# A change to a kernel

A Trainium2 kernel in raw Bass for eight cores. Each change is traced through the code before it is run; then its result is given, and at the end why.

## The inputs

From the reference program:

~~~python
kernel_name = 'mk_adj_resnorm_d2_adj_r2_579776'
_drawn_inputs = setup_inputs
def setup_inputs(seed: int=0):
    np.random.seed(seed)
    _w = jnp.asarray
    def _rec_inputs():
        import jax
        import jax.numpy as jnp
        _gk = jax.random.key(seed)
        x = 7.22e-05 + 1 * jax.random.normal(jax.random.fold_in(_gk, 1), (8, 1024, 256), jnp.float32)
        _w = (1.0 + jnp.arange(1024, dtype=jnp.float32)) ** (-0.5)
        _w = _w / _w.mean()
        _pij = jnp.clip(0.0078125 * _w[:, None] * _w[None, :], 0.0, 1.0)
        _a = jax.random.uniform(jax.random.fold_in(_gk, 2), (8, 1024, 1024)) < _pij
        _a = jnp.logical_or(_a, jnp.swapaxes(_a, -1, -2))
        _a = jnp.logical_or(_a, jnp.eye(1024, dtype=bool))
        _af = _a.astype(jnp.float32)
        _af = _af * jax.random.uniform(jax.random.fold_in(_gk, 3), (8, 1024, 1024), jnp.float32, 0.05, 1)
        adj = _af
        return (x, adj)
    x, adj = _rec_inputs()
    def _L0_gnn_setup():
        import jax, jax.numpy as jnp
        import numpy as np
        key = jax.random.key(seed)
        k1, k2, k3 = jax.random.split(key, 3)
        B, N, F, D = (8, 1024, 256, 256)
        x = jax.random.normal(k1, (B, N, F), dtype=jnp.float32)
        a = jax.random.uniform(k2, (B, N, N), dtype=jnp.float32)
        kernel = jax.random.normal(k3, (F, D), dtype=jnp.float32) * (1.0 / np.sqrt(F))
        return {'x': x, 'a': a, 'kernel': kernel}
    _L0_gnn_all = _L0_gnn_setup()
    _L0_gnn_in = {k: v for k, v in _L0_gnn_all.items() if k in ('kernel',)}
    del _L0_gnn_all
    def _L1_gnn_setup():
        import jax, jax.numpy as jnp
        import numpy as np
        EPS = 1e-06
        key = jax.random.key(seed)
        k1, k2, k3 = jax.random.split(key, 3)
        B, N, F, O = (8, 2048, 256, 256)
        x = jax.random.normal(k1, (B, N, F), dtype=jnp.float32)
        adj = jax.random.uniform(k2, (B, N, N), dtype=jnp.float32)
        W = jax.random.normal(k3, (O, 2 * F), dtype=jnp.float32) * (1.0 / np.sqrt(2 * F))
        return {'x': x, 'adj': adj, 'W': W}
    _L1_gnn_all = _L1_gnn_setup()
    _L1_gnn_in = {k: v for k, v in _L1_gnn_all.items() if k in ('W',)}
    del _L1_gnn_all
    return {'x': x, 'adj': adj, 'L0_gnn_kernel': _L0_gnn_in['kernel'], 'L1_gnn_W': _L1_gnn_in['W']}
def setup_inputs(seed=0):
    import zlib
    import numpy as np
    out = dict(_drawn_inputs(seed))
    spreads = {}
    factors = {}
    for name, (base, spread) in spreads.items():
        noise = np.random.default_rng([zlib.crc32(name.encode()), seed]).standard_normal(out[name].shape)
        drawn = base * np.exp(spread * noise) if base else spread * noise
        out[name] = jnp.asarray(drawn.astype(out[name].dtype))
    for name, factor in factors.items():
        out[name] = (out[name] * factor).astype(out[name].dtype)
    return out
~~~

## The kernel

This version passes the check below. Lines that stand in the diff are not repeated here, as marked.

~~~python
import concourse.bass as bass
from concourse import mybir
from contextlib import ExitStack
P = 128
def graph_layers(nc: bass.Bass, adjt: bass.AP, x: bass.AP, xt: bass.AP, k0: bass.AP, w1: bass.AP, out: bass.AP):
    fp32, fp16, bf16, u32 = mybir.dt.float32, mybir.dt.float16, mybir.dt.bfloat16, mybir.dt.uint32
    ALU = mybir.AluOpType
    ACT = mybir.ActivationFunctionType
    AX = mybir.AxisListType
    T = adjt.shape[0]
    F = x.shape[2]
    FT = F // P
    PIECES = xt.shape[0]
    PER = T // PIECES
    N = T * P
    LN_EPS = 1e-5
    DEG_EPS = 1e-6
    DOWN = 2.0 ** -13
    LEAST = 2.0 ** -20
    LEAST_Y = 2.0 ** -10
    EXPONENT = 0x7F800000
    X1_UP = 2.0 ** 11
    Z_DOWN = 2.0 ** -19
# ... lines 24 to 32 stand in the diff
            return ctx.enter_context(nc.sbuf_tensor(name, shape, dt))
        def ps(name):
            return ctx.enter_context(nc.psum_tensor(name, [P, 512], fp32))
        def sem(name):
            return ctx.enter_context(nc.semaphore(name))
        def sems(name, n):
            return [sem(f"{name}{i}") for i in range(n)]
# ... lines 40 to 46 stand in the diff
        x_in, x_up = sb("x_in", [P, T, F]), sb("x_up", [P, T, F])
# ... lines 48 to 54 stand in the diff
        x1t_h, x1t_l = sb("x1t_h", [P, T, FT, P], fp16), sb("x1t_l", [P, T, FT, P], fp16)
        u, v, pre1, res = sb("u", [P, T, F]), sb("v", [P, 2, F]), sb("pre1", [P, 2, F]), sb("res", [P, T, F])
        stats, moments = sb("stats", [P, 2, T, 6]), sb("moments", [P, 2, T, 2])
        last_stats = sb("last_stats", [P, 2, 6])
        std, rstd, less_mean = sb("std", [P, 2, T]), sb("rstd", [P, 2, T]), sb("less_mean", [P, T])
# ... lines 60 to 65 stand in the diff
        deg, deg_least, deg_q = sb("deg", [P, T]), sb("deg_least", [P, T]), sb("deg_q", [P, 1])
        deg_kept, deg_scaled, rdeg = sb("deg_kept", [P, T]), sb("deg_scaled", [P, T]), sb("rdeg", [P, T])
        agg_ps = [ps(f"agg_ps{i}") for i in range(3)]
        sum_ps = ps("sum_ps")
        tr_ps, uz_ps = [ps(f"tr_ps{i}") for i in range(2)], [ps(f"uz_ps{i}") for i in range(2)]
        y_banks = uz_ps + tr_ps
        k_ps, y_sum_ps, mask_ps = agg_ps[0], agg_ps[1], agg_ps[2]
        agg1_ps = [sum_ps, agg_ps[2], agg_ps[0], agg_ps[1]]
        LATE = len(agg1_ps)
        def pair(p):
            return slice(PER * p, PER * (p + 1))
        def y_pair(p):
            return y_banks[p][:].rearrange("p (t f) -> p t f", t=PER)
        def half(h):
            return slice(h * F // 2, (h + 1) * F // 2)
        def last_bank(h):
            return agg1_ps[(T - 1 + h) % LATE]
        def col(tile, c):
            return tile[:, c:c + 1]
        k_loaded, w_loaded, stored = sem("k_loaded"), sem("w_loaded"), sem("stored")
        xt_loaded, adj_loaded, x_loaded = sems("xt_loaded", PIECES), sems("adj_loaded", T), sems("x_loaded", 3)
        warm_ready, ident_zero, ident_ready, consts = sem("warm_ready"), sem("ident_zero"), sem("ident_ready"), sem("consts")
        k_mag_ready, k_top_done, k_top_ready, k_row_ready = sem("k_mag_ready"), sem("k_top_done"), sem("k_top_ready"), sem("k_row_ready")
        k_all_done, k_down_ready, y_sum_done, ys_ready = sem("k_all_done"), sem("k_down_ready"), sem("y_sum_done"), sem("ys_ready")
# ... lines 90 to 100 stand in the diff
        agg1_done, v_ready, pre1_ready, out_ready = sem("agg1_done"), sem("v_ready"), sem("pre1_ready"), sem("out_ready")
        stats_ready, moments_ready, std_ready, rstd_ready = (sems(n, 2) for n in ("stats_ready", "moments_ready", "std_ready", "rstd_ready"))
        X_PARTS = [(0, 2), (2, 4), (4, T)]
        X_PART_OF = [0, 0, 1, 1, 2, 2, 2, 2]
        STORES = [(0, T // 2), (T // 2, T - 2), (T - 2, T - 1), (T - 1, T)]
        block = ctx.enter_context(nc.Block())
        @block.sync
        def _(sp):
            def load_xt(p):
                sp.dma_start(xt_in[:, p], xt[p]).then_inc(xt_loaded[p], 16)
            def load_adj(i):
                sp.dma_start(adj_in[:, i], adjt[i]).then_inc(adj_loaded[i], 16)
            def load_x(part):
                first, end = X_PARTS[part]
                sp.dma_start(x_in[:, first:end], x[:, first:end]).then_inc(x_loaded[part], 16)
            sp.dma_start(k_in[:], k0).then_inc(k_loaded, 16)
            for p in range(PIECES):
                load_xt(p)
            load_adj(0)
            load_adj(1)
            load_x(0)
            load_adj(2)
            sp.dma_start(w_in[:], w1).then_inc(w_loaded, 16)
            load_adj(3)
            load_x(1)
            load_adj(4)
            load_adj(5)
            load_x(2)
            load_adj(6)
            load_adj(7)
            for first, end in STORES:
                sp.wait_ge(out_ready, end)
                sp.dma_start(out[:, first:end], res[:, first:end]).then_inc(stored, 16)
            sp.wait_ge(stored, 16 * len(STORES))
        @block.gpsimd
        def _(pool):
            nc.gpsimd.memset(ident[:], 0.0).then_inc(ident_zero, 1)
            pool.wait_ge(ident_zero, 1)
            nc.gpsimd.affine_select(out=ident[:], in_=ident[:], compare_op=ALU.not_equal, fill=1.0, base=0,
                                    pattern=[[-1, P]], channel_multiplier=1).then_inc(ident_ready, 1)
            nc.gpsimd.memset(ones_row[:], 1.0).then_inc(consts, 1)
            nc.gpsimd.memset(eps1[:], LN_EPS * X1_UP ** 2).then_inc(consts, 1)
            nc.gpsimd.memset(down[:], DOWN).then_inc(consts, 1)
            nc.gpsimd.memset(least[:], LEAST / P).then_inc(consts, 1)
# ... lines 145 to 180 stand in the diff
            def project_y(p):
                pe.wait_ge(xt_loaded[p], 16)
                for t in range(PER):
                    for k in range(FT):
                        last = nc.tensor.matmul(y_pair(p)[:, t], xt_in[:, p, k, t * P:(t + 1) * P], k_in[:, k],
                                                start=(k == 0), stop=(k == FT - 1))
                last.then_inc(y_done, 1)
            def sum_rows(i):
                pe.wait_ge(abs_ready, i // PER + 1)
                for k in range(FT):
                    last = nc.tensor.matmul(mask_ps[:, i:i + 1], xt_abs[:, i // PER, k, i % PER * P:(i % PER + 1) * P], ones[:, 0:1],
                                            start=(k == 0), stop=(k == FT - 1))
                last.then_inc(mask_done, 1)
# ... lines 194 to 229 stand in the diff
                last.then_inc(agg0_done, 1)
            def aggregate1(i, first=0, end=T):
# ... lines 232 to 240 stand in the diff
                for k in range(first, end):
                    if i < LATE:
                        pe.wait_ge(zl_ready, k + 1)
                    nc.tensor.matmul(bank[:, 0:F], adj_block(adj_h, i, k), z_h[:, k], start=(k == 0), stop=False)
                    nc.tensor.matmul(bank[:, 0:F], adj_block(adj_h, i, k), z_l[:, k], start=False, stop=False)
                    last = nc.tensor.matmul(bank[:, 0:F], adj_block(adj_l, i, k), z_h[:, k], start=False, stop=(k == T - 1))
                if end == T:
                    last.then_inc(agg1_done, 1)
            def aggregate1_last():
                i = T - 1
                for h in range(2):
                    bank = last_bank(h)[:, half(h)]
                    pe.wait_ge(v_ready, i + h - LATE + 1)
                    for k in range(T):
                        nc.tensor.matmul(bank, adj_block(adj_h, i, k), z_h[:, k, half(h)], start=(k == 0), stop=False)
                        nc.tensor.matmul(bank, adj_block(adj_h, i, k), z_l[:, k, half(h)], start=False, stop=False)
                        last = nc.tensor.matmul(bank, adj_block(adj_l, i, k), z_h[:, k, half(h)], start=False, stop=(k == T - 1))
                    last.then_inc(agg1_done, 1)
            def transpose_x1(i):
                pe.wait_ge(x1_ready, i + 1)
# ... lines 261 to 267 stand in the diff
            def project_uz(i):
                pe.wait_ge(x1tl_ready, i + 1)
                if i >= 2:
# ... lines 271 to 277 stand in the diff
                    nc.tensor.matmul(uz_ps[i % 2][:], x1t_l[:, i, k], w_h[:, k], start=False, stop=False)
                if i == 0:
                    pe.wait_ge(wl_ready, 1)
                for k in range(FT):
                    last = nc.tensor.matmul(uz_ps[i % 2][:], x1t_h[:, i, k], w_l[:, k], start=False, stop=(k == FT - 1))
                last.then_inc(uz_done, 1)
            pe.wait_ge(warm_ready, 1)
            for _ in range(WARM_UPS):
                nc.tensor.matmul(agg_ps[2][:, 0:2 * P], warm[:, 0:P], warm[:], start=True, stop=True)
            pe.wait_ge(k_loaded, 16)
            project_y(0)
            pe.wait_ge(ident_ready, 1)
# ... lines 290 to 296 stand in the diff
            pe.wait_ge(k_down_ready, 1)
            for p in range(PIECES):
                sum_x(p)
            nc.tensor.matmul(y_sum_ps[:, 0:1], down[:], least_y[:], start=False, stop=True).then_inc(y_sum_done, 1)
# ... lines 301 to 324 stand in the diff
                transpose_x1(i - 2)
                low_y_high(i)
            aggregate1(0, 0, 5)
            project_uz(T - 3)
            transpose_x1(T - 2)
            aggregate1(1, 0, 5)
            project_uz(T - 2)
            transpose_x1(T - 1)
# ... lines 333 to 342 stand in the diff
        @block.scalar
        def _(act):
            def abs_x(p):
                act.wait_ge(xt_loaded[p], 16)
                with nc.allow_low_precision("a bound from above that only sets a power of two"):
                    nc.scalar.activation(xt_abs[:, p], xt_in[:, p], ACT.Abs, accum_out=x_sums[:, p:p + 1]).then_inc(abs_ready, 1)
# ... lines 349 to 364 stand in the diff
                if layer == 0:
                    act.wait_ge(eps0_ready, i + 1)
                nc.scalar.activation(std[:, layer, i:i + 1], moments[:, layer, i, 1:2], ACT.Sqrt, bias=eps1[:] if layer else col(eps0, i),
                                     scale=1.0 if layer else 1.0 / X1_UP ** 2).then_inc(std_ready[layer], 1)
            def x1t_high(i):
                act.wait_ge(tr_done, i + 1)
                if i >= 2:
                    act.wait_ge(uz_done, i - 1)
                nc.scalar.activation(x1t_h[:, i].rearrange("p k m -> p (k m)"), tr_ps[i % 2][:, 0:F], ACT.Copy).then_inc(x1th_ready, 1)
            def take_z(i):
                act.wait_ge(uz_done, i + 1)
                nc.scalar.activation(z_h[:, i], uz_ps[i % 2][:, F:2 * F], ACT.Copy, scale=Z_DOWN).then_inc(zh_ready, 1)
            def take_u(i):
                if i == 0:
                    act.wait_ge(inv_w_ready, 1)
                act.wait_ge(zl_ready, i + 1)
                nc.scalar.activation(u[:, i], uz_ps[i % 2][:, 0:F], ACT.Copy, scale=inv_w[:]).then_inc(u_ready, 1)
            act.wait_ge(consts, 4)
            nc.scalar.activation(root_first[:], eps1[:], ACT.Sqrt)
            abs_x(0)
            abs_x(1)
# ... lines 386 to 406 stand in the diff
            take_z(T - 3)
            x1t_high(T - 2)
            take_u(T - 3)
            take_z(T - 2)
            x1t_high(T - 1)
            take_u(T - 2)
            take_z(T - 1)
            take_u(T - 1)
            for i in range(T):
# ... lines 416 to 448 stand in the diff
                dve.wait_ge(stats_ready[layer], T + 1 if halves else i + 1)
                nc.vector.bn_aggr(moments[:, layer, i], last_stats[:].rearrange("p h s -> p (h s)") if halves else stats[:, layer, i]).then_inc(moments_ready[layer], 1)
            def negate_mean(i):
                dve.wait_ge(moments_ready[0], i + 1)
                nc.vector.tensor_scalar(col(less_mean, i), moments[:, 0, i, 0:1], -1.0, None, ALU.mult).then_inc(less_ready, 1)
            def inverse_root(layer, i):
                dve.wait_ge(std_ready[layer], i + 1)
                nc.vector.reciprocal(rstd[:, layer, i:i + 1], std[:, layer, i:i + 1]).then_inc(rstd_ready[layer], 1)
            def norm1(i):
                dve.wait_ge(rstd_ready[1], i + 1)
# ... lines 459 to 464 stand in the diff
                nc.vector.tensor_tensor(x1t_l[:, i].rearrange("p k m -> p (k m)"), tr_ps[i % 2][:, 0:F],
                                        x1t_h[:, i].rearrange("p k m -> p (k m)"), ALU.subtract).then_inc(x1tl_ready, 1)
            def z_low(i):
# ... lines 468 to 482 stand in the diff
                dve.wait_ge(deg_step, 4)
                nc.vector.tensor_scalar(deg_scaled[:], deg[:], deg_q[:], None, ALU.mult).then_inc(deg_step, 1)
                dve.wait_ge(deg_step, 5)
                nc.vector.reciprocal(rdeg[:], deg_scaled[:]).then_inc(rdeg_ready, 1)
            def divide(i):
                if i == 0:
                    dve.wait_ge(rdeg_ready, 1)
                dve.wait_ge(u_ready, i + 1)
                dve.wait_ge(agg1_done, i + 1)
                nc.vector.scalar_tensor_tensor(v[:, i % 2], agg1_ps[i % LATE][:, 0:F], rdeg[:, i:i + 1], u[:, i],
                                               ALU.mult, ALU.add).then_inc(v_ready, 1)
            def residual(i):
                dve.wait_ge(v_ready, i + 1)
                nc.vector.scalar_tensor_tensor(pre1[:, i % 2], v[:, i % 2], 0.0, x1[:, i], ALU.max, ALU.add).then_inc(pre1_ready, 1)
            def divide_half(h):
                dve.wait_ge(u_ready, T)
                dve.wait_ge(agg1_done, T + h)
                nc.vector.scalar_tensor_tensor(v[:, (T - 1) % 2, half(h)], last_bank(h)[:, half(h)], rdeg[:, T - 1:T],
                                               u[:, T - 1, half(h)], ALU.mult, ALU.add).then_inc(v_ready, 1)
            def residual_half(h):
                dve.wait_ge(v_ready, T + h)
                nc.vector.scalar_tensor_tensor(pre1[:, (T - 1) % 2, half(h)], v[:, (T - 1) % 2, half(h)], 0.0, x1[:, T - 1, half(h)],
                                               ALU.max, ALU.add).then_inc(pre1_ready, 1)
            def sums_half(h):
                dve.wait_ge(pre1_ready, T + h)
                nc.vector.bn_stats(last_stats[:, h], pre1[:, (T - 1) % 2, half(h)]).then_inc(stats_ready[1], 1)
            nc.vector.memset(warm[:], 0.0).then_inc(warm_ready, 1)
            dve.wait_ge(k_loaded, 16)
            nc.vector.tensor_reduce(k_mag[:], k_in[:], AX.XY, ALU.max, apply_absolute_value=True).then_inc(k_mag_ready, 1)
            dve.wait_ge(k_top_done, 1)
            nc.vector.tensor_reduce(k_top[:], k_ps[0:1, 0:P], AX.X, ALU.max).then_inc(k_top_ready, 1)
            dve.wait_ge(k_top_ready, 1)
            dve.wait_ge(consts, 1)
# ... lines 516 to 554 stand in the diff
            norm0_first(T - 1)
            inverse_root(0, T - 1)
            z_low(T - 3)
            x1t_low(T - 2)
            inverse_degrees()
            z_low(T - 2)
            x1t_low(T - 1)
            z_low(T - 1)
            divide(0)
            residual(0)
            sums(1, 0)
            for i in range(1, T - 2):
                divide(i)
                variance(1, i - 1)
                residual(i)
                inverse_root(1, i - 1)
                sums(1, i)
                norm1(i - 1)
            i, last = T - 2, T - 1
            variance(1, i - 1)
            inverse_root(1, i - 1)
            norm1(i - 1)
            divide(i)
            residual(i)
            sums(1, i)
            divide_half(0)
            variance(1, i)
            residual_half(0)
            inverse_root(1, i)
            sums_half(0)
            divide_half(1)
            residual_half(1)
            sums_half(1)
            variance(1, last)
            norm1(i)
            inverse_root(1, last)
            norm1(last)
def kernel(x, adj, L0_gnn_kernel, L1_gnn_W):
    import numpy as np
    import concourse.bacc as bacc
    from concourse.bass_utils import run_bass_kernel_spmd
    x, adj, k0, w1 = (np.asarray(a) for a in (x, adj, L0_gnn_kernel, L1_gnn_W))
    B, N, F = x.shape
    T, FT = N // P, F // P
    PIECES = T // 2
    split = {
        "adjt": adj.reshape(B, T, P, T, P).transpose(0, 1, 4, 3, 2).reshape(B, T, P, T * P),
        "x": x.reshape(B, T, P, F).transpose(0, 2, 1, 3),
        "xt": x.reshape(B, PIECES, N // PIECES, FT, P).transpose(0, 1, 4, 3, 2),
    }
    shared = {
        "k0": k0.reshape(FT, P, F).transpose(1, 0, 2),
        "w1": w1.reshape(F, 2, FT, P).transpose(3, 2, 1, 0).reshape(P, FT, 2 * F),
    }
    split, shared = ({n: np.ascontiguousarray(a) for n, a in arrays.items()} for arrays in (split, shared))
    per_core = [{**{n: a[b] for n, a in split.items()}, **shared} for b in range(B)]
    nc = bacc.Bacc("TRN2", target_bir_lowering=False, num_devices=1)
    aps = {n: nc.dram_tensor(n, a.shape, mybir.dt.from_np(a.dtype), kind="ExternalInput").ap() for n, a in per_core[0].items()}
    out = nc.dram_tensor("out", (P, T, F), mybir.dt.float32, kind="ExternalOutput").ap()
    graph_layers(nc, aps["adjt"], aps["x"], aps["xt"], aps["k0"], aps["w1"], out)
    results = run_bass_kernel_spmd(nc, per_core, core_ids=list(range(B))).results
    return np.stack([r["out"].transpose(1, 0, 2).reshape(N, F) for r in results])
~~~

## The check

Each version is built for the chip and then run in the instruction-level simulator with its race detector on. The run must end, and the outputs must be finite and agree with the reference within bounds. A version can fail by a data race, a semaphore race, a deadlock, NaN or inf, wrong values, a read of memory that it has not written, or a refusal by the build. The simulator fills memory that was never written with NaN and refuses most reads of bytes that still belong to an earlier tile. The race detector takes semaphore waits and drains, with what follows from them, as order. Queue order serves between TensorE's matmuls and transposes, except in the row-tile case below; on another engine it does not order a compute instruction's write after an earlier compute instruction's read, whatever the distance. It also counts as data races, when nothing orders them, two engines on one PSUM bank and 32-partition quadrant, reads included; two matmuls from different row tiles of one tiling mode into one bank and quadrant; and two Pool instructions in which different Q7 cores both read or both write the same 16 partitions, the cores being counted from each operand's start partition. A wait on an engine's compute instruction covers its earlier compute instructions. Most reads of SBUF or PSUM bytes last written under another tensor's name are refused, padding included.

## Change 1, to the kernel above

~~~diff
--- before.py
+++ after.py
@@ -24,9 +24,7 @@
     MASKED = 2.0 ** 40
     WARM_UPS = 16
     assert T == 8 and PER == 2 and FT == 2
-    OF_ADJ, OF_W, COLUMNS = [0, 1, 2, 4, 5, 6, 7, 8], 3, 9
-    BATCHES = [(0, 1), (1, 1), (2, 1), (3, 2), (5, 1), (6, 1), (7, 1), (8, 1)]
-    WA3 = 3
+    OF_W, COLUMNS = T, T + 1
     ctx = ExitStack()
     with ctx:
         def sb(name, shape, dt=fp32):
@@ -40,7 +38,7 @@
         warm = sb("warm", [P, 2 * P], fp16)
         ident = sb("ident", [P, P])
         ones = sb("ones", [P, 1], bf16)
-        down, least, least_y = sb("down", [P, P], bf16), sb("least", [P, 2], bf16), sb("least_y", [P, 1], bf16)
+        down, least, least_y = sb("down", [P, P], bf16), sb("least", [P, 1], bf16), sb("least_y", [P, 1], bf16)
         ones_row = sb("ones_row", [1, P])
         k_in, w_in = sb("k_in", [P, FT, F]), sb("w_in", [P, FT, 2 * F])
         xt_in, xt_abs = sb("xt_in", [P, PIECES, FT, PER * P]), sb("xt_abs", [P, PIECES, FT, PER * P], bf16)
@@ -48,7 +46,7 @@
         adj_in = sb("adj_in", [P, T, N])
         adj_h, adj_l = sb("adj_h", [P, T, N], fp16), sb("adj_l", [P, T, N], fp16)
         w_h, w_l = sb("w_h", [P, FT, 2 * F], fp16), sb("w_l", [P, FT, 2 * F], fp16)
-        y = sb("y", [P, T, F])
+        y, rel0 = sb("y", [P, T, F + 2]), sb("rel0", [P, F])
         y_h, y_l = sb("y_h", [P, T, F + 2], fp16), sb("y_l", [P, T, F], fp16)
         z_h, z_l = sb("z_h", [P, T, F], fp16), sb("z_l", [P, T, F], fp16)
         pre0, x1 = sb("pre0", [P, T, F]), sb("x1", [P, T, F])
@@ -60,6 +58,7 @@
         eps1, root_first = sb("eps1", [P, 1]), sb("root_first", [P, 1])
         k_mag, k_top, k_row, k_down = sb("k_mag", [P, 1]), sb("k_top", [1, 1]), sb("k_row", [1, P]), sb("k_down", [P, P], bf16)
         x_sums, y_s, masked = sb("x_sums", [P, PIECES], bf16), sb("y_s", [P, 1]), sb("masked", [P, T])
+        kept0 = sb("kept0", [P, 1])
         mag = sb("mag", [P, COLUMNS], bf16)
         scale, inv_w = sb("scale", [P, COLUMNS]), sb("inv_w", [P, 1])
         up, eps0 = sb("up", [P, T]), sb("eps0", [P, T])
@@ -90,11 +89,12 @@
         yf_ready = sems("yf_ready", PIECES)
         abs_ready, mask_done, masked_ready = sem("abs_ready"), sem("mask_done"), sem("masked_ready")
         mag_ready, w_mag_ready = sems("mag_ready", T), sem("w_mag_ready")
-        sum_done, scale_ready = sems("sum_done", len(BATCHES)), sems("scale_ready", len(BATCHES))
+        sum_done, scale_ready = sems("sum_done", COLUMNS), sems("scale_ready", COLUMNS)
+        rel0_ready, kept0_ready = sem("rel0_ready"), sem("kept0_ready")
         up_ready, eps0_ready, xup_ready, inv_w_ready = sem("up_ready"), sem("eps0_ready"), sem("xup_ready"), sem("inv_w_ready")
         y_done, yh_ready, yl_ready = sem("y_done"), sem("yh_ready"), sem("yl_ready")
         adjh_ready, adjl_ready, wh_ready, wl_ready = sem("adjh_ready"), sem("adjl_ready"), sem("wh_ready"), sem("wl_ready")
-        agg0_done, pre0_ready, less_ready, x1_ready = sem("agg0_done"), sem("pre0_ready"), sem("less_ready"), sem("x1_ready")
+        agg0_done, pre0_first, pre0_ready, less_ready, x1_ready = sem("agg0_done"), sem("pre0_first"), sem("pre0_ready"), sem("less_ready"), sem("x1_ready")
         tr_done, x1th_ready, x1tl_ready = sem("tr_done"), sem("x1th_ready"), sem("x1tl_ready")
         uz_done, u_ready, zh_ready, zl_ready = sem("uz_done"), sem("u_ready"), sem("zh_ready"), sem("zl_ready")
         deg_kept_ready, deg_step, rdeg_ready = sem("deg_kept_ready"), sem("deg_step"), sem("rdeg_ready")
@@ -145,36 +145,36 @@
             nc.gpsimd.memset(least_y[:], LEAST_Y / P).then_inc(consts, 1)
             nc.gpsimd.memset(ones[:], 1.0).then_inc(consts, 1)
             nc.gpsimd.memset(y_h[:, :, F:F + 2], 1.0).then_inc(consts, 1)
-            def y_high(p):
-                pool.wait_ge(ys_ready, 1)
-                pool.wait_ge(yf_ready[p], 1)
-                nc.gpsimd.tensor_scalar(y_h[:, pair(p), 0:F], y[:, pair(p)], y_s[:], 1.0, ALU.mult, ALU.mult).then_inc(yh_ready, 1)
+            nc.gpsimd.memset(y[:, :, F:F + 2], 1.0).then_inc(consts, 1)
+            nc.gpsimd.memset(col(eps0, 0), LN_EPS / X1_UP ** 2).then_inc(eps0_ready, 1)
             def adj_high(i):
                 pool.wait_ge(scale_ready[i], 1)
-                nc.gpsimd.tensor_scalar(adj_h[:, i], adj_in[:, i], col(scale, OF_ADJ[i]), 1.0, ALU.mult, ALU.mult).then_inc(adjh_ready, 1)
-            def x_scaled(i):
-                nc.gpsimd.tensor_scalar(col(up, i), col(scale, OF_ADJ[i]), y_s[:], 1.0, ALU.mult, ALU.mult).then_inc(up_ready, 1)
-                pool.wait_ge(x_loaded[X_PART_OF[i]], 16)
-                pool.wait_ge(up_ready, i + 1)
-                nc.gpsimd.tensor_scalar(x_up[:, i], x_in[:, i], col(up, i), 1.0, ALU.mult, ALU.mult).then_inc(xup_ready, 1)
+                nc.gpsimd.tensor_scalar(adj_h[:, i], adj_in[:, i], col(scale, i), 1.0, ALU.mult, ALU.mult).then_inc(adjh_ready, 1)
+            def units(i):
+                nc.gpsimd.tensor_scalar(col(up, i), col(scale, i), y_s[:], 1.0, ALU.mult, ALU.mult).then_inc(up_ready, 1)
+                pool.wait_ge(up_ready, i)
                 nc.gpsimd.tensor_scalar(col(eps0, i), col(up, i), col(up, i), LN_EPS / X1_UP ** 2, ALU.mult, ALU.mult).then_inc(eps0_ready, 1)
+            def add_x_first():
+                pool.wait_ge(x_loaded[0], 16)
+                pool.wait_ge(rel0_ready, 1)
+                nc.gpsimd.tensor_tensor(pre0[:, 0], rel0[:], x_in[:, 0], ALU.add).then_inc(pre0_first, 1)
             def norm0(i):
                 pool.wait_ge(rstd_ready[0], i + 1)
                 pool.wait_ge(less_ready, i + 1)
                 nc.gpsimd.tensor_scalar(x1[:, i], pre0[:, i], col(less_mean, i), rstd[:, 0, i:i + 1], ALU.add, ALU.mult).then_inc(x1_ready, 1)
-            y_high(0)
-            y_high(1)
-            adj_high(0)
-            y_high(2)
-            y_high(3)
-            x_scaled(0)
+            pool.wait_ge(ys_ready, 1)
             adj_high(1)
-            x_scaled(1)
-            for i in range(2, T):
+            units(1)
+            add_x_first()
+            adj_high(2)
+            units(2)
+            norm0(0)
+            for i in range(3, T):
                 adj_high(i)
-                x_scaled(i)
+                units(i)
                 norm0(i - 2)
             norm0(T - 2)
+            adj_high(0)
             norm0(T - 1)
         @block.tensor
         def _(pe):
@@ -194,36 +194,44 @@
             def sum_x(p):
                 pe.wait_ge(abs_ready, p + 1)
                 nc.tensor.matmul(y_sum_ps[:, 0:1], k_down[:], x_sums[:, p:p + 1], start=(p == 0), stop=False)
-            def sum_magnitudes(b):
-                first, count = BATCHES[b]
-                pe.wait_ge(mag_ready[b], 1)
-                if b == WA3:
-                    pe.wait_ge(w_mag_ready, 1)
-                if b > 0:
-                    pe.wait_ge(scale_ready[b - 1], 1)
-                nc.tensor.matmul(sum_ps[:, first:first + count], down[:], mag[:, first:first + count], start=True, stop=False)
-                nc.tensor.matmul(sum_ps[:, first:first + count], down[:], least[:, 0:count], start=False, stop=True).then_inc(sum_done[b], 1)
+            def sum_magnitudes(c, ready, before=None):
+                pe.wait_ge(ready, 1)
+                if before is not None:
+                    pe.wait_ge(scale_ready[before], 1)
+                nc.tensor.matmul(col(sum_ps, c), down[:], col(mag, c), start=True, stop=False)
+                nc.tensor.matmul(col(sum_ps, c), down[:], least[:], start=False, stop=True).then_inc(sum_done[c], 1)
             def adj_block(part, i, k):
                 return part[:, i, k * P:(k + 1) * P]
-            def high_y_high(i, first=0, end=T):
+            def aggregate_plain(first, end):
                 if first == 0:
-                    pe.wait_ge(adjh_ready, i + 1)
-                    if i == 2:
-                        pe.wait_ge(masked_ready, 1)
-                    if i >= 3:
-                        pe.wait_ge(pre0_ready, i - 2)
-                        pe.wait_ge(deg_kept_ready, i - 2)
+                    pe.wait_ge(adj_loaded[0], 16)
                 for k in range(first, end):
-                    if i == 0 and k % PER == 0:
+                    if k % PER == 0:
+                        pe.wait_ge(yf_ready[k // PER], 1)
+                    last = nc.tensor.matmul(agg_ps[0][:, 0:F + 1], adj_block(adj_in, 0, k), y[:, k, 0:F + 1], start=(k == 0), stop=(k == T - 1))
+                if end == T:
+                    last.then_inc(agg0_done, 1)
+            def high_y_high(i):
+                pe.wait_ge(adjh_ready, i)
+                if i == 2:
+                    pe.wait_ge(masked_ready, 1)
+                if i == 3:
+                    pe.wait_ge(rel0_ready, 1)
+                    pe.wait_ge(deg_kept_ready, 1)
+                if i > 3:
+                    pe.wait_ge(pre0_ready, i - 3)
+                    pe.wait_ge(deg_kept_ready, i - 2)
+                for k in range(T):
+                    if i == 1 and k % PER == 0:
                         pe.wait_ge(yh_ready, k // PER + 1)
                     nc.tensor.matmul(agg_ps[i % 3][:, 0:F + 1], adj_block(adj_h, i, k), y_h[:, k, 0:F + 1], start=(k == 0), stop=False)
             def high_y_low(i):
                 for k in range(T):
-                    if i == 0 and k % PER == 0:
+                    if i == 1 and k % PER == 0:
                         pe.wait_ge(yl_ready, k // PER + 1)
                     nc.tensor.matmul(agg_ps[i % 3][:, 0:F], adj_block(adj_h, i, k), y_l[:, k], start=False, stop=False)
             def low_y_high(i):
-                pe.wait_ge(adjl_ready, i + 1)
+                pe.wait_ge(adjl_ready, i)
                 for k in range(T):
                     last = nc.tensor.matmul(agg_ps[i % 3][:, 0:F + 1], adj_block(adj_l, i, k), y_h[:, k, 0:F + 1],
                                             start=False, stop=(k == T - 1))
@@ -232,9 +240,10 @@
                 bank = agg1_ps[i % LATE]
                 if first == 0:
                     if i == 0:
-                        pe.wait_ge(scale_ready[T - 1], 1)
+                        pe.wait_ge(adjl_ready, T)
+                        pe.wait_ge(scale_ready[0], 1)
                     elif i < LATE:
-                        pe.wait_ge(pre0_ready, i + 5)
+                        pe.wait_ge(pre0_ready, i + 4)
                         pe.wait_ge(deg_kept_ready, i + 5)
                     else:
                         pe.wait_ge(v_ready, i - LATE + 1)
@@ -261,7 +270,7 @@
                 if i >= 2:
                     pe.wait_ge(x1tl_ready, i - 1)
                 else:
-                    pe.wait_ge(yf_ready[2 + i], 1)
+                    pe.wait_ge(yl_ready, 3 + i)
                 for k in range(FT):
                     last = nc.tensor.transpose(tr_ps[i % 2][:, k * P:(k + 1) * P], x1[:, i, k * P:(k + 1) * P], ident[:])
                 last.then_inc(tr_done, 1)
@@ -271,7 +280,7 @@
                     pe.wait_ge(u_ready, i - 1)
                     pe.wait_ge(zl_ready, i - 1)
                 else:
-                    pe.wait_ge(yf_ready[i], 1)
+                    pe.wait_ge(yl_ready, 1 + i)
                 pe.wait_ge(wh_ready, 1)
                 for k in range(FT):
                     nc.tensor.matmul(uz_ps[i % 2][:], x1t_h[:, i, k], w_h[:, k], start=(k == 0), stop=False)
@@ -290,7 +299,7 @@
             pe.wait_ge(k_mag_ready, 1)
             nc.tensor.transpose(k_ps[0:1, 0:P], k_mag[:], ident[:]).then_inc(k_top_done, 1)
             project_y(1)
-            pe.wait_ge(consts, 7)
+            pe.wait_ge(consts, 8)
             pe.wait_ge(k_row_ready, 1)
             nc.tensor.matmul(k_ps[:, P:2 * P], ones_row[:], k_row[:], start=True, stop=True).then_inc(k_all_done, 1)
             project_y(2)
@@ -301,24 +310,22 @@
             project_y(3)
             for i in range(T):
                 sum_rows(i)
-            sum_magnitudes(0)
-            high_y_high(0, 0, PER)
-            sum_magnitudes(1)
-            high_y_high(0, PER, T)
-            high_y_low(0)
-            low_y_high(0)
-            sum_magnitudes(2)
+            aggregate_plain(0, 6)
+            sum_magnitudes(1, mag_ready[1])
+            aggregate_plain(6, T)
             high_y_high(1)
+            sum_magnitudes(2, mag_ready[2], before=1)
             high_y_low(1)
             low_y_high(1)
-            sum_magnitudes(WA3)
+            sum_magnitudes(3, mag_ready[3], before=2)
             high_y_high(2)
+            sum_magnitudes(OF_W, w_mag_ready, before=3)
             high_y_low(2)
             transpose_x1(0)
             low_y_high(2)
             for i in range(3, T):
-                if i + 1 < T:
-                    sum_magnitudes(i + 1)
+                c = (i + 1) % T
+                sum_magnitudes(c, mag_ready[c], before=OF_W if i == 3 else i)
                 high_y_high(i)
                 project_uz(i - 3)
                 high_y_low(i)
@@ -333,10 +340,11 @@
             aggregate1(0, 5, 7)
             aggregate1(1, 5, 7)
             project_uz(T - 1)
-            aggregate1(2, 0, 7)
-            aggregate1(3, 0, 7)
-            for i in range(LATE):
-                aggregate1(i, T - 1, T)
+            aggregate1(2, 0, 5)
+            aggregate1(0, T - 1, T)
+            aggregate1(1, T - 1, T)
+            aggregate1(2, 5, T)
+            aggregate1(3)
             for i in range(LATE, T - 1):
                 aggregate1(i)
             aggregate1_last()
@@ -349,16 +357,29 @@
             def abs_adj(i):
                 act.wait_ge(adj_loaded[i], 16)
                 with nc.allow_low_precision("a bound from above that only sets a power of two"):
-                    nc.scalar.activation(adj_l[:, i].bitcast(bf16), adj_in[:, i], ACT.Abs, accum_out=col(mag, OF_ADJ[i])).then_inc(mag_ready[i], 1)
+                    nc.scalar.activation(adj_l[:, i].bitcast(bf16), adj_in[:, i], ACT.Abs, accum_out=col(mag, i)).then_inc(mag_ready[i], 1)
             def abs_w():
                 act.wait_ge(w_loaded, 16)
                 with nc.allow_low_precision("a bound from above that only sets a power of two"):
                     nc.scalar.activation(w_l[:].bitcast(bf16), w_in[:], ACT.Abs, accum_out=col(mag, OF_W)).then_inc(w_mag_ready, 1)
             def keep_y(p):
                 act.wait_ge(y_done, p + 1)
-                nc.scalar.activation(y[:, pair(p)], y_pair(p), ACT.Copy).then_inc(yf_ready[p], 1)
+                nc.scalar.activation(y[:, pair(p), 0:F], y_pair(p), ACT.Copy).then_inc(yf_ready[p], 1)
+            def y_high(p):
+                if p == 0:
+                    act.wait_ge(ys_ready, 1)
+                act.wait_ge(yf_ready[p], 1)
+                nc.scalar.activation(y_h[:, pair(p), 0:F], y[:, pair(p), 0:F], ACT.Copy, scale=y_s[:]).then_inc(yh_ready, 1)
+            def relu_first():
+                act.wait_ge(kept0_ready, 1)
+                act.wait_ge(agg0_done, 1)
+                nc.scalar.activation(rel0[:], agg_ps[0][:, 0:F], ACT.Relu, scale=kept0[:]).then_inc(rel0_ready, 1)
+            def x_scaled(i):
+                act.wait_ge(x_loaded[X_PART_OF[i]], 16)
+                act.wait_ge(up_ready, i)
+                nc.scalar.activation(x_up[:, i], x_in[:, i], ACT.Copy, scale=col(up, i)).then_inc(xup_ready, 1)
             def w_high():
-                act.wait_ge(scale_ready[WA3], 1)
+                act.wait_ge(scale_ready[OF_W], 1)
                 nc.scalar.activation(w_h[:], w_in[:], ACT.Copy, scale=col(scale, OF_W)).then_inc(wh_ready, 1)
             def root(layer, i):
                 act.wait_ge(moments_ready[layer], i + 1)
@@ -386,21 +407,28 @@
             keep_y(0)
             abs_x(2)
             abs_x(3)
-            abs_adj(0)
+            for p in range(PIECES):
+                y_high(p)
             abs_adj(1)
             abs_adj(2)
+            relu_first()
+            abs_adj(3)
+            x_scaled(1)
+            root(0, 0)
             abs_w()
-            abs_adj(3)
-            root(0, 0)
+            abs_adj(4)
+            x_scaled(2)
             w_high()
-            abs_adj(4)
+            root(0, 1)
             x1t_high(0)
-            root(0, 1)
             for i in range(3, T):
                 root(0, i - 1)
                 if i + 2 < T:
                     abs_adj(i + 2)
+                elif i + 2 == T:
+                    abs_adj(0)
                 take_z(i - 3)
+                x_scaled(i)
                 x1t_high(i - 2)
                 take_u(i - 3)
             root(0, T - 1)
@@ -416,33 +444,37 @@
                 root(1, i)
         @block.vector
         def _(dve):
-            def set_scale(b):
-                first, count = BATCHES[b]
-                dve.wait_ge(sum_done[b], 1)
-                nc.vector.tensor_scalar(scale[:, first:first + count].bitcast(u32), sum_ps[:, first:first + count].bitcast(u32), EXPONENT, EXPONENT,
-                                        ALU.bitwise_and, ALU.bitwise_xor).then_inc(scale_ready[b], 1)
+            def set_scale(c):
+                dve.wait_ge(sum_done[c], 1)
+                nc.vector.tensor_scalar(col(scale, c).bitcast(u32), col(sum_ps, c).bitcast(u32), EXPONENT, EXPONENT,
+                                        ALU.bitwise_and, ALU.bitwise_xor).then_inc(scale_ready[c], 1)
             def keep_y(p):
                 dve.wait_ge(y_done, p + 1)
-                nc.vector.tensor_copy(y[:, pair(p)], y_pair(p)).then_inc(yf_ready[p], 1)
+                nc.vector.tensor_copy(y[:, pair(p), 0:F], y_pair(p)).then_inc(yf_ready[p], 1)
             def y_low(p):
                 dve.wait_ge(yh_ready, p + 1)
-                nc.vector.scalar_tensor_tensor(y_l[:, pair(p)], y[:, pair(p)], y_s[:], y_h[:, pair(p), 0:F],
+                nc.vector.scalar_tensor_tensor(y_l[:, pair(p)], y_pair(p), y_s[:], y_h[:, pair(p), 0:F],
                                                ALU.mult, ALU.subtract).then_inc(yl_ready, 1)
             def adj_low(i):
-                dve.wait_ge(adjh_ready, i + 1)
-                nc.vector.scalar_tensor_tensor(adj_l[:, i], adj_in[:, i], col(scale, OF_ADJ[i]), adj_h[:, i],
+                dve.wait_ge(adjh_ready, i if i else T)
+                nc.vector.scalar_tensor_tensor(adj_l[:, i], adj_in[:, i], col(scale, i), adj_h[:, i],
                                                ALU.mult, ALU.subtract).then_inc(adjl_ready, 1)
             def w_low():
                 dve.wait_ge(wh_ready, 1)
                 nc.vector.scalar_tensor_tensor(w_l[:], w_in[:], col(scale, OF_W), w_h[:], ALU.mult, ALU.subtract).then_inc(wl_ready, 1)
             def add_x(i):
-                if i == 0:
+                if i == 1:
                     dve.wait_ge(masked_ready, 1)
                 dve.wait_ge(agg0_done, i + 1)
-                dve.wait_ge(xup_ready, i + 1)
+                dve.wait_ge(xup_ready, i)
                 nc.vector.scalar_tensor_tensor(pre0[:, i], agg_ps[i % 3][:, 0:F], col(masked, i), x_up[:, i], ALU.max, ALU.add).then_inc(pre0_ready, 1)
             def sums(layer, i):
-                dve.wait_ge((pre0_ready, pre1_ready)[layer], i + 1)
+                if layer == 1:
+                    dve.wait_ge(pre1_ready, i + 1)
+                elif i == 0:
+                    dve.wait_ge(pre0_first, 1)
+                else:
+                    dve.wait_ge(pre0_ready, i)
                 nc.vector.bn_stats(stats[:, layer, i], pre1[:, i % 2] if layer else pre0[:, i]).then_inc(stats_ready[layer], 1)
             def variance(layer, i):
                 halves = (layer, i) == (1, T - 1)
@@ -459,6 +491,8 @@
                 nc.vector.tensor_scalar(res[:, i], pre1[:, i % 2], moments[:, 1, i, 0:1], rstd[:, 1, i:i + 1], ALU.subtract, ALU.mult).then_inc(out_ready, 1)
             def keep_degree(i):
                 dve.wait_ge(agg0_done, i + 1)
+                if i == 0:
+                    dve.wait_ge(rel0_ready, 1)
                 nc.vector.tensor_copy(deg_kept[:, i:i + 1], agg_ps[i % 3][:, F:F + 1]).then_inc(deg_kept_ready, 1)
             def x1t_low(i):
                 dve.wait_ge(x1th_ready, i + 1)
@@ -468,15 +502,16 @@
                 dve.wait_ge(zh_ready, i + 1)
                 nc.vector.scalar_tensor_tensor(z_l[:, i], uz_ps[i % 2][:, F:2 * F], Z_DOWN, z_h[:, i], ALU.mult, ALU.subtract).then_inc(zl_ready, 1)
             def norm0_first(i):
-                add_x(i)
-                keep_degree(i)
+                if i:
+                    add_x(i)
+                    keep_degree(i)
                 sums(0, i)
                 variance(0, i)
                 negate_mean(i)
             def inverse_degrees():
                 nc.vector.tensor_scalar(deg_q[:], col(scale, OF_W), Z_DOWN, None, ALU.mult).then_inc(deg_step, 1)
-                for first, end in ((0, 3), (3, T)):
-                    nc.vector.tensor_scalar(deg_least[:, first:end], scale[:, OF_ADJ[first]:OF_ADJ[end - 1] + 1], DEG_EPS, None, ALU.mult).then_inc(deg_step, 1)
+                nc.vector.tensor_scalar(deg_least[:], scale[:, 0:T], DEG_EPS, None, ALU.mult).then_inc(deg_step, 1)
+                nc.vector.tensor_scalar(col(deg_kept, 0), col(deg_kept, 0), col(scale, 0), None, ALU.mult).then_inc(deg_step, 1)
                 dve.wait_ge(deg_kept_ready, T)
                 dve.wait_ge(deg_step, 3)
                 nc.vector.tensor_tensor(deg[:], deg_kept[:], deg_least[:], ALU.max).then_inc(deg_step, 1)
@@ -516,39 +551,39 @@
             nc.vector.tensor_scalar(k_row[:], ones_row[:], k_top[:], None, ALU.mult).then_inc(k_row_ready, 1)
             dve.wait_ge(k_all_done, 1)
             nc.vector.tensor_scalar(k_down[:], k_ps[:, P:2 * P], DOWN, None, ALU.mult).then_inc(k_down_ready, 1)
+            dve.wait_ge(consts, 8)
             keep_y(1)
-            keep_y(2)
             dve.wait_ge(y_sum_done, 1)
             nc.vector.tensor_scalar(y_s[:].bitcast(u32), y_sum_ps[:, 0:1].bitcast(u32), EXPONENT, EXPONENT,
                                     ALU.bitwise_and, ALU.bitwise_xor).then_inc(ys_ready, 1)
+            keep_y(2)
             y_low(0)
-            set_scale(0)
             keep_y(3)
             y_low(1)
+            y_low(2)
             dve.wait_ge(mask_done, T)
             nc.vector.tensor_scalar(masked[:], mask_ps[:, 0:T], 0.0, MASKED, ALU.is_le, ALU.mult).then_inc(masked_ready, 1)
-            adj_low(0)
+            nc.vector.tensor_scalar(kept0[:], mask_ps[:, 0:1], 0.0, None, ALU.is_gt).then_inc(kept0_ready, 1)
+            y_low(3)
             set_scale(1)
-            y_low(2)
-            y_low(3)
             adj_low(1)
+            keep_degree(0)
             set_scale(2)
             norm0_first(0)
+            set_scale(3)
             adj_low(2)
-            set_scale(WA3)
             inverse_root(0, 0)
+            set_scale(OF_W)
             norm0_first(1)
+            adj_low(3)
+            inverse_root(0, 1)
             w_low()
             nc.vector.reciprocal(inv_w[:], col(scale, OF_W)).then_inc(inv_w_ready, 1)
             x1t_low(0)
-            adj_low(3)
-            inverse_root(0, 1)
             for i in range(3, T):
-                if i + 1 < T:
-                    set_scale(i + 1)
+                set_scale((i + 1) % T)
                 norm0_first(i - 1)
-                if i + 1 < T:
-                    adj_low(i + 1)
+                adj_low((i + 1) % T)
                 inverse_root(0, i - 1)
                 z_low(i - 3)
                 x1t_low(i - 2)
~~~

### Trace

1. Hunks in order.
- Constants: `OF_ADJ`, `BATCHES`, `WA3` go. Column c of `mag`/`scale` is adjacency row c, and `OF_W` is 8.
- `least` shrinks to one column.
- `y` widens to F+2. `rel0` and `kept0` are new.
- Semaphores: nine each of `sum_done` and `scale_ready`; new `rel0_ready`, `kept0_ready`, `pre0_first`.
- Pool: loses `y_high` and `x_scaled`. Gains a memset of y's tail, a memset of eps0 column 0, `units` and `add_x_first`. `adj_high(0)` moves near the end.
- PE: `aggregate_plain` on agg_ps[0] in fp32, one-column magnitude sums, shifted wait values, `yl_ready` guards on the uz/tr banks, `consts` 8, and a new order for aggregate1.
- ACT: gains `y_high`, `relu_first` and `x_scaled`; `abs_adj(0)` comes late.
- DVE: shifted counts, `kept0`, and a loop that ends with `set_scale(0)` and `adj_low(0)`.

2. Constants and tail columns. Increments on `consts`: ones_row, eps1, down, least, least_y, ones, y_h, y, which is 8. PE waits for 8 before `aggregate_plain` reads `y[:, k, 0:F + 1]`. ACT's `keep_y(0)` waits only for consts 4, but it writes columns 0:256 while the memset writes 256:258. The bytes are disjoint.

3. Can uz/tr banks be overwritten while `y_low(p)` still reads them? Banks 0..3 are uz0, uz1, tr0, tr1. `project_uz(0)` and `(1)` wait for yl_ready 1 and 2; `transpose_x1(0)` and `(1)` wait for 3 and 4. Every reader is covered. ACT's read of bank 0 in `keep_y(0)` precedes `y_high(0)`, whose yh_ready increment `y_low(0)` awaits, so the two readers do not meet.

4. sum_ps. PE order is columns 1, 2, 3, 8, 4, 5, 6, 7, 0. The `before` values are none, 1, 2, 3, 8, 4, 5, 6, 7. Each new write follows DVE's read of the previous one. DVE's set_scale order is the same: 1, 2, 3, 8, then `(i + 1) % T` for 4, 5, 6, 7, 0.

5. agg_ps[0]. `aggregate_plain` follows PE's wait on `k_down_ready`, so DVE has finished with k_ps. ACT reads it in `relu_first` after agg0_done 1. DVE's `keep_degree(0)` waits for rel0_ready, so ACT and DVE do not collide. `high_y_high(3)` waits for rel0_ready and deg_kept 1.

6. agg_ps[2] is also mask_ps. `kept0` reads it after `masked_ready` has fired, while `high_y_high(2)` names only masked_ready. Is `kept0` unordered? It also waits for adjh_ready 2, which comes from `adj_high(2)` after scale_ready[2]. DVE's `set_scale(2)` is issued after `kept0`, and a wait on a later instruction covers earlier ones. This closes.

7. Shifted counts. pre0_ready covers rows 1..7, so row r gives count r. `high_y_high(4)` needs row 1 and waits for `i - 3` = 1. `aggregate1(1)` takes agg_ps[2], last used by row 5, and waits for 5; `aggregate1(2)` waits for 6 and `aggregate1(3)` for 7. xup_ready and up_ready count from row 1 and are waited at i. eps0_ready gets 1 from the memset, then i+1 from `units(i)`. All agree.

8. Early progress across engines.
- ACT runs `y_high(0..3)`, `abs_adj(1)`, `abs_adj(2)`, `relu_first`. The last needs kept0 and agg0_done 1, and PE gets there once mag_ready[1] is set.
- DVE `adj_low(1)` needs adjh 1, given by Pool after scale_ready[1].
- `norm0_first(0)` needs pre0_first, which Pool gives after rel0_ready.
- `adj_low(3)` needs adjh 3; Pool reaches it after `norm0(0)`, needing rstd_ready[0] 1 from `inverse_root(0, 0)`, already earlier on DVE. No cycle so far.

9. adjh_ready by hand. Pool's order is `adj_high(1)`, `(2)`, then in the loop 3..7, and finally `norm0(T - 2)`, `adj_high(0)`, `norm0(T - 1)`. Row i in 1..7 gives count i, and row 0 gives 8. `dve.wait_ge(adjh_ready, i if i else T)` asks for 8 for row 0, so the number matches.

10. DVE loop, first and middle trips. Trip i=3: `norm0_first(2)`, then `adj_low(4)` waiting for adjh 4, then `inverse_root(0, 2)`. Pool gives adjh 4 after `norm0(1)`, which needs rstd 2 from `inverse_root(0, 1)`, issued before the loop. Trip i=5: `adj_low(6)` needs Pool past `norm0(3)`, which needs rstd 4 from `inverse_root(0, 3)` in trip 4. It runs.

11. Last trip, i=7: `set_scale(0)`, `norm0_first(6)`, `adj_low(0)` waiting for adjh_ready 8, and only after that `inverse_root(0, 6)`. Pool's last loop trip gives adjh 7 and runs `norm0(5)`, with rstd 6 from trip 6. Next Pool meets `norm0(6)`: `pool.wait_ge(rstd_ready[0], i + 1)` asks for 7. The rstd_ready[0] increments so far are rows 0 to 5, which is 6. The seventh is `inverse_root(0, 6)`, behind DVE's blocked wait. `adj_high(0)` stands behind Pool's blocked wait.

12. Could another increment break the loop? adjh_ready is raised only in `adj_high`, and rstd_ready only in `inverse_root`. The removed guard `if i + 1 < T:` had kept any `adj_low` out of trip 7. Each engine's queue is in order, so nothing passes the wait. The cycle is DVE `adj_low(0)` → Pool `adj_high(0)` → Pool `norm0(6)` wait → DVE `inverse_root(0, 6)` → DVE `adj_low(0)`. It holds on every schedule.

13. Remaining places. In `inverse_degrees`, deg_step counts q, least and the column 0 scaling, 3 in all, matching the wait for 3. The in-place product on deg_kept column 0 follows DVE waits on later stats increments, which cover `keep_degree(0)`. `aggregate1(0)` also waits for adjl_ready 8 and would stall with the cycle.

14. Weighing. No race was found before that point; bank handovers and counts agree. The certain fault is the two-engine cycle in trip i=7, with DVE at adjh_ready 8 (value 7) and Pool at rstd_ready[0] 7 (value 6). The forecast is a deadlock before any row is stored.

Verdict before the run: it deadlocks (chance of passing: 2 in 100).

### Result

The version deadlocked.

~~~text
DeadlockException: Deadlock detected!
simulate(): machine quiescent with 10 timeline(s) still parked — deadlock:
  Core 0: DVE waits for PL, PL waits for DVE.
  Core 0: DVE is stuck at I-1196 (TensorScalarPtr, kernel.py:460): adjh_ready (Sem173) is 7 and must be >= 8. PL I-155 (TensorScalarPtr, kernel.py:152) would add 1, but comes 2 instructions after I-152, where PL is stuck.
  Core 0: PL is stuck at I-152 (EventSemaphore, just before kernel.py:164): rstd_ready0 (Sem202) is 6 and must be >= 7. DVE I-1198 (Reciprocal, kernel.py:488) would add 1, but comes 1 instruction after I-1196, where DVE is stuck; 1 more instruction would add to it.
  Core 0: SP is stuck at I-70 (DMACopy, kernel.py:133): out_ready (Sem195) is 0 and must be >= 4. DVE I-1256 (TensorScalarPtr, kernel.py:491) would add 1, but comes 33 instructions after I-1196, where DVE is stuck; 7 more instructions would add to it.
  Core 0: ACT is stuck at I-984 (Activation, kernel.py:402): zl_ready (Sem188) is 4 and must be >= 5. DVE I-1200 (TensorScalarPtr, kernel.py:503) would add 1, but comes 2 instructions after I-1196, where DVE is stuck; 3 more instructions would add to it.
  Core 0: PE is stuck at I-563 (EventSemaphore, jus
~~~

## Trying a fix

Step 11 found it: DVE at adjh_ready 7 of 8 is `adj_low(0)`, PL at rstd_ready0 6 of 7 is `norm0(T - 2)`, ahead of `adj_high(0)`. Moving `adj_high(0)` before that norm supplies count 8; its `scale_ready[0]` comes from `set_scale(0)`, before DVE's blocked wait.

~~~diff
--- before.py
+++ after.py
@@ -174,6 +174,6 @@
                 units(i)
                 norm0(i - 2)
+            adj_high(0)
             norm0(T - 2)
-            adj_high(0)
             norm0(T - 1)
         @block.tensor
~~~

Pool reaches `adj_high(0)` after `norm0(5)`, whose rstd count 6 comes from DVE's trip i=6. Its scale needs PE's column 0 sum, whose `mag_ready[0]` ACT gives in trip i=5. Then adjh_ready reaches 8 and `inverse_root(0, 6)` follows. Row 0 still gives count 8, so no wait value changes. The recounted tail of aggregate1 and `inverse_degrees` agrees; the remaining risk is a race or wrong values that the stall hid. Chance of passing: 88 in 100.

The patched version passed the check.

The passing run bears out the cure: with `adj_high(0)` ahead of `norm0(T - 2)`, the two queues no longer wait on each other; it was not run on a chip. No wait is loosened and every part of the change stays, but `norm0(6)` now queues behind `adj_high(0)`. Issuing `inverse_root(0, i - 1)` before `adj_low` would break the same cycle on Vector's side (not run). The forecast's "ACT gives in trip i=5" is false: `elif i + 2 == T` puts `abs_adj(0)` in trip i=6.

## Why change 1 failed

The deciding rule comes from the code and the message: a wait may not stand ahead, on its own queue, of an instruction that its own satisfaction depends on. Before the change, Pool issued `adj_high(0)` ahead of every `norm0`, and the guard `if i + 1 < T:` kept `adj_low` out of Vector's last trip.

A chip would be harmed too (not run): the Trainium skill's page on debugging hangs lists unsatisfiable semaphore waits as a cause, and nothing in the code lets either queue pass its wait.

The trace in hindsight. Steps 11 and 12 decided it, and they hold: step 11 by recounting both values at the last trip, step 12 by finding no other increment of either semaphore. Step 9 had only checked that the total reaches 8, and step 11 rightly went on to ask when.

The patched version differs from the failing one only in the place of `adj_high(0)`, so its result settles, for the simulator, the bank handovers of steps 3 to 6 and the counts of steps 7 and 13. The trace named no second fault, and none showed.

To carry over. When a change moves one row's work to the end of a rotated loop and drops the guard that skipped it, check, besides the semaphore's final total, that from the last trip on the two engines do not each stand at a wait ahead of the instruction that the other's wait needs. One such wait alone is harmless: in the patched version `adj_low(0)` still waits ahead of `inverse_root(0, 6)`.
